# A change to a kernel

A Trainium2 kernel in raw Bass. Each change is traced through the code before it is run; then its result is given, and at the end why.

## The inputs

From the reference program:

~~~python
kernel_name = 'mk_gps_d1_gnn_r8_3eda02'
~~~

The reference program's inputs, by name, type and shape:

~~~text
x: float32 [6250, 256]
src: int32 [200000]
dst: int32 [200000]
L0_gnn_W: float32 [256, 256]
L0_gnn_att_src: float32 [8, 32]
L0_gnn_att_dst: float32 [8, 32]
L0_gnn_bias: float32 [256]
L0_mix_Wqkv: float32 [768, 256]
L0_mix_bqkv: float32 [768]
L0_mix_Wproj: float32 [256, 256]
L0_mix_bproj: float32 [256]
L0_mix_temperature: float32 [1, 8, 1, 1]
L0_ffn_gate_w: float32 [256, 16]
L0_ffn_gate_b: float32 [16]
L0_ffn_w1: float32 [16, 256, 512]
L0_ffn_b1: float32 [16, 512]
L0_ffn_w2: float32 [16, 512, 256]
L0_ffn_b2: float32 [16, 256]
L0_ffn_gamma: float32 [256]
L0_ffn_beta: float32 [256]
~~~

## The kernel

This version passes the check below. Parts that the changes do not touch are left out, as marked.

~~~python
from contextlib import ExitStack
import concourse.bass as bass
from concourse import mybir
F32 = mybir.dt.float32
BF16 = mybir.dt.bfloat16
I32 = mybir.dt.int32
U32 = mybir.dt.uint32
ALU = mybir.AluOpType
ACT = mybir.ActivationFunctionType
AXX = mybir.AxisListType.X
RMAX = bass.bass_isa.ReduceOp.max
P = 128
# ... lines 13 to 16 left out
C = D // H
# ... lines 18 to 21 left out
TILES_PER_CHUNK = 4
CHUNK = TILES_PER_CHUNK * P
CHUNKS = 392
STEPS = CHUNKS + BLOCKS - 1
# ... lines 26 to 47 left out
R = 4
# ... lines 49 to 59 left out
assert CHUNKS * CHUNK >= E and CHUNKS == OCT * (T - 1)
def wait(eng, sem, value):
    if isinstance(value, int) and value <= 0:
        return
    eng.wait_ge(sem, value)
# ... lines 65 to 70 left out
def ring(eng, count, slots, body):
    for j in range(slots):
        body(j, j)
    with eng.Fori(1, count // slots) as i:
        for j in range(slots):
            body(i * slots + j, j)
def ring_peeled(eng, count, slots, body):
    ring(eng, count - slots, slots, body)
    for j in range(slots):
        body(count - slots + j, j)
def moments(dve, mv, st):
    m, v = mv[:, :, 0], mv[:, :, 1]
    dve.tensor_tensor(m, st[:, :, 1], st[:, :, 4], ALU.subtract)
    dve.tensor_tensor(st[:, :, 0], st[:, :, 2], st[:, :, 5], ALU.add)
    dve.drain()
    dve.tensor_tensor(v, m, m, ALU.mult)
    dve.drain()
    dve.tensor_scalar(v, v, 0.25, None, ALU.mult)
    dve.tensor_tensor(m, st[:, :, 1], st[:, :, 4], ALU.add)
    dve.drain()
    dve.scalar_tensor_tensor(out=v, in0=st[:, :, 0], scalar=1.0 / D, in1=v, op0=ALU.mult, op1=ALU.add)
    dve.tensor_scalar(m, m, 0.5, None, ALU.mult)
    dve.drain()
def bcast_rows(ap, n):
    return ap.unsqueeze(0).broadcast_to([P, n])
def gps_layer(nc, x, src, dst, gnn_W, att_src, att_dst, gnn_bias, Wqkv, bqkv, Wproj, bproj, temperature,
              gate_w, gate_b, w1, b1, w2, b2, gamma, beta, out):
    top = ExitStack()
    def sb(name, shape, dt=F32, ctx=None):
        return (ctx or top).enter_context(nc.sbuf_tensor(name, shape, dt))
    def ps(name, shape, ctx):
        return ctx.enter_context(nc.psum_tensor(name, shape, F32))
    def sem(name, ctx=None):
        return (ctx or top).enter_context(nc.semaphore(name))
    with top:
        node_rows = nc.dram_tensor("node_rows", (T * P, ROW), F32).ap()
        qn_dram = nc.dram_tensor("qn_dram", (TQ * P, D), F32).ap()
        src_pad = nc.dram_tensor("src_pad", (CHUNKS, CHUNK), I32).ap()
        dst_pad = nc.dram_tensor("dst_pad", (CHUNKS, CHUNK), I32).ap()
        dst_bc = nc.dram_tensor("dst_bc", (4 * P, CHUNK), BF16).ap()
        slot_x = nc.dram_tensor("slot_x", ((SPARE + 1) * SLOT_ROWS, D), F32).ap()
        slot_y = nc.dram_tensor("slot_y", (SLOT_TILES * SLOT_ROWS, D), F32).ap()
        b1_cols = nc.dram_tensor("b1_cols", (NEXP, P, FF // P), F32).ap()
        resid = sb("resid", [P, T, D])
# ... lines 115 to 120 stand in the diff
        ident_bf = sb("ident_bf", [P, P], BF16)
        adm_parts = sb("adm_parts", [P, T, 3, 2 * H], BF16)
        b_gnn = sb("b_gnn", [P, D])
        acc = sb("acc", [P, T, ROW])
        early = ExitStack()
        wp_t = sb("wp_t", [P, 2, D], ctx=early)
        b_proj = sb("b_proj", [P, D], ctx=early)
        mix_w = sb("mix_w", [P, FCH, H, C], ctx=early)
        w_far = sb("w_far", [P, 2, P], ctx=early)
        w_lin = sb("w_lin", [P, 2, P], ctx=early)
        w_gram = sb("w_gram", [P, 2, P], ctx=early)
        k_col = sb("k_col", [P, 2], ctx=early)
        v_col = sb("v_col", [P, 2], ctx=early)
        c_col = sb("c_col", [P, 1], ctx=early)
        sel_sum = sb("sel_sum", [P, FEAT], ctx=early)
        sel_far = sb("sel_far", [P, P], ctx=early)
        head_ones = sb("head_ones", [P, P], ctx=early)
        W_Q = D + 2 * H
        HT = FEAT // 2
        GK = HT + 1
# ... lines 141 to 150 stand in the diff
        b_qkv = sb("b_qkv", [P, 3 * D], ctx=setup)
        ss_scale = sb("ss_scale", [P, 2 * H], ctx=setup)
        nrm_scale = sb("nrm_scale", [P, 2 * H], ctx=setup)
        mv = sb("mv", [P, T, 2], ctx=setup)
        rstd = sb("rstd", [P, T], ctx=setup)
        nmr = sb("nmr", [P, T], ctx=setup)
        a_s = sb("a_s", [P, T, H], ctx=setup)
        meet = sb("meet", [P, FCH + 1, C], ctx=setup)
        tg_sb = [sb(f"tg_sb{i}", [P, GK + P + 1], ctx=setup) for i in range(2)]
        with ExitStack() as c:
            raw = sb("raw", [P, 6, D], ctx=c)
            raw_w = sb("raw_w", [P, 2, D], ctx=c)
            raw_p = sb("raw_p", [P, 2, D], ctx=c)
            gw_t = sb("gw_t", [P, 2, D], ctx=c)
            att_bd = sb("att_bd", [P, 2, 2 * H], ctx=c)
            zrow = sb("zrow", [P, D], ctx=c)
            temp_b = sb("temp_b", [P, H], ctx=c)
            pad_i = sb("pad_i", [P, CHUNK], I32, ctx=c)
            pad_s = sb("pad_s", [P, CHUNK], I32, ctx=c)
            iota_i = sb("iota_i", [P, P], I32, ctx=c)
            iota_ci = sb("iota_ci", [P, 1], I32, ctx=c)
            b1_raw = sb("b1_raw", [NEXP * FF // P, P], ctx=c)
            b1_t = sb("b1_t", [P, NEXP * FF // P], ctx=c)
            st6 = sb("st6", [P, T, 6], ctx=c)
            once = sb("once", [P, 2 * C], ctx=c)
            p_meet = ps("s1_pmeet", [P, 512], c)
            pt = [ps(f"s1_pt{i}", [P, 512], c) for i in range(2)]
            pw = ps("s1_pw", [P, 512], c)
            x_zeroed = sem("x_zeroed", c)
            x_in = [sem(f"x_in{i}", c) for i in range(4)]
            x_rest_in = sem("x_rest_in", c)
            w_in = sem("w_in", c)
            b_in = sem("b_in", c)
            att_zeroed = sem("att_zeroed", c)
            att_in = sem("att_in", c)
            pads_set = sem("pads_set", c)
            scratch_out = sem("scratch_out", c)
            ident_ready = sem("ident_ready", c)
            turned = sem("turned", c)
            copied = sem("copied", c)
            b1_out = sem("b1_out", c)
            watt_ready = sem("watt_ready", c)
            iotas = sem("iotas", c)
            var_ready = sem("var_ready", c)
# ... lines 195 to 207 left out
            def _(sp):
# ... lines 209 to 222 left out
                    for k, a in enumerate((att_src, att_dst)):
                        sp.dma_start(att_bd[p0:p0 + C, h // 4, k * H + h:k * H + h + 1],
                                     a[h:h + 1, :].rearrange("a c -> c a")).then_inc(att_in, 16)
                sp.wait_ge(pads_set, 3)
                full = E // CHUNK
                rest = E - full * CHUNK
                for lst, pad, pads in ((src, src_pad, pad_s), (dst, dst_pad, pad_i)):
                    sp.dma_start(pad[0:full, :], lst[0:full * CHUNK].rearrange("(a b) -> a b", b=CHUNK)).then_inc(scratch_out, 16)
                    sp.dma_start(pad[full:full + 1, 0:rest], lst[full * CHUNK:E].unsqueeze(0)).then_inc(scratch_out, 16)
                    sp.dma_start(pad[full:full + 1, rest:CHUNK], pads[0:1, 0:CHUNK - rest]).then_inc(scratch_out, 16)
                    sp.dma_start(pad[full + 1:CHUNKS, :], pads[0:CHUNKS - full - 1, :]).then_inc(scratch_out, 16)
                sp.dma_start(slot_x[SPARE * SLOT_ROWS:(SPARE + 1) * SLOT_ROWS, :].rearrange("(t p) f -> p t f", p=P),
                             zrow[:].unsqueeze(1).broadcast_to([P, SLOT_ROWS // P, D])).then_inc(scratch_out, 16)
                for t in range(T, TQ):
                    sp.dma_start(qn_dram[t * P:(t + 1) * P, :], zrow[:]).then_inc(scratch_out, 16)
                sp.wait_ge(scratch_out, (9 + TQ - T) * 16)
                sp.wait_ge(copied, len(turns) + 1)
                sp.dma_start(b1_cols.rearrange("e p c -> p e c"), b1_t[:].rearrange("p (e c) -> p e c", e=NEXP)).then_inc(b1_out, 16)
                sp.wait_ge(b1_out, 16)
            @block.gpsimd
            def _(pool):
                pool.memset(ident[:], 0.0)
                pool.memset(ones[:], 1.0)
                pool.memset(valid[:], 1.0)
                pool.iota(iota_i[:], [[1, P]], base=0, channel_multiplier=0)
                pool.iota(iota_ci[:], [[1, 1]], base=0, channel_multiplier=1).then_inc(iotas, 1)
                pool.drain()
                pool.affine_select(out=ident[:], in_=ident[:], compare_op=ALU.not_equal, fill=1.0, base=0,
                                   pattern=[[-1, P]], channel_multiplier=1).then_inc(ident_ready, 1)
                pool.affine_select(out=valid[:], in_=valid[:], compare_op=ALU.is_ge, fill=0.0, base=N - 1,
                                   pattern=[[-P, T]], channel_multiplier=-1)
                for ap, vec, n in ((b_qkv, bqkv, 3 * D), (b_proj, bproj, D), (b_gnn, gnn_bias, D)):
                    pool.dma_start(ap[:], bcast_rows(vec, n)).then_inc(b_in, 16)
                pool.dma_start(temp_b[:], bcast_rows(temperature.rearrange("a h b c -> (a h b c)"), H)).then_inc(b_in, 16)
            @block.vector
            def _(dve):
                dve.memset(resid[:, NFULL:T, :], 0.0).then_inc(x_zeroed, 1)
                dve.memset(att_bd[:], 0.0).then_inc(att_zeroed, 1)
                dve.memset(pad_s[:], 0).then_inc(pads_set, 1)
                dve.memset(pad_i[:], PAD_DST).then_inc(pads_set, 1)
                dve.memset(zrow[:], 0.0).then_inc(pads_set, 1)
                dve.memset(ss_scale[:, 0:H], SCALE * SCALE)
                dve.memset(ss_scale[:, H:2 * H], 1.0)
                dve.memset(nrm_scale[:, H:2 * H], SCALE)
                dve.wait_ge(iotas, 1)
# ... lines 268 to 273 stand in the diff
                    dve.tensor_reduce(once[:, half * C:(half + 1) * C], ident[:].rearrange("p (j i) -> p i j", i=C), AXX, ALU.add)
                dve.memset(head_ones[:], 0.0)
                dve.memset(c_col[:], SCALE ** 4 * C_COEF)
                dve.drain()
                for j in range(HALF):
                    dve.memset(head_ones[j * C:(j + 1) * C, j * C:(j + 1) * C], 1.0)
                base = once[:, 0:1]
                dve.tensor_tensor(sel_sum[:].rearrange("p (d i) -> p d i", i=C), once[:, 0:C].unsqueeze(1).broadcast_to([P, DIAGS - 1, C]),
                                  bass.AP(base.tensor, base.offset, [[base.ap[0][0], P], [1, DIAGS - 1], [1, C]]), ALU.add).then_inc(sel_built, 1)
                id4 = ident[:].rearrange("p (j a b) -> p j a b", j=HALF, a=2)
                far4 = sel_far[:].rearrange("p (j a b) -> p j a b", j=HALF, a=2)
                for a in range(2):
                    dve.tensor_tensor(far4[:, :, a, :], id4[:, :, 0, :], id4[:, :, 1, :], ALU.add)
                dve.tensor_tensor(meet[:, FCH, :], once[:, 0:C], once[:, DIAGS - 1:DIAGS - 1 + C], ALU.add)
                for t in range(T):
                    if t % (NFULL // 4) == 0 and t < NFULL:
                        dve.wait_ge(x_in[t // (NFULL // 4)], 16)
                    if t == NFULL:
                        dve.wait_ge(x_rest_in, 16)
                    dve.bn_stats(st6[:, t, :], resid[:, t, :])
                dve.drain()
                moments(dve, mv, st6)
                dve.tensor_scalar(rstd[:], mv[:, :, 1], LN_EPS, None, ALU.add).then_inc(var_ready, 1)
                dve.wait_ge(std_ready, 1)
                dve.reciprocal(rstd[:], rstd[:])
                dve.drain()
                dve.scalar_tensor_tensor(out=nmr[:], in0=mv[:, :, 0], scalar=-1.0, in1=rstd[:], op0=ALU.mult, op1=ALU.mult)
                dve.wait_ge(b_in, 4 * 16)
                dve.tensor_scalar(nrm_scale[:, 0:H], temp_b[:], SCALE * SCALE, None, ALU.mult)
                dve.wait_ge(meet_turned, 1)
                dve.tensor_copy(meet[:, 0:FCH, :], p_meet[:, 0:FCH * C].rearrange("p (m i) -> p m i", i=C))
                dve.drain()
                dve.tensor_scalar(meet[0:C, 0, :], meet[0:C, 0, :], -0.5, None, ALU.mult)
            @block.tensor
            def _(pe):
                pe.wait_ge(ident_ready, 1)
                pe.wait_ge(sel_built, 1)
                for m in range(FCH):
                    mm = pe.transpose(p_meet[:, m * C:(m + 1) * C], sel_sum[0:C, m * P:(m + 1) * P], ident[0:C, 0:C])
                mm.then_inc(meet_turned, 1)
                pe.wait_ge(w_in, 5 * 16)
                for n, (a, _) in enumerate(turns):
                    if n >= 2:
                        pe.wait_ge(copied, n - 1)
                    pe.transpose(pt[n % 2][:, 0:P], a, ident[:]).then_inc(turned, 1)
# ... lines 319 to 346 left out
        with ExitStack() as c:
# ... lines 348 to 375 left out
            ones_set = sem("ones_set", c)
# ... lines 377 to 399 left out
            def _(act):
                def normalise(t, s):
                    act.activation(xn[s][:], resid[:, bass.ds(t, 1), :].rearrange("p a f -> p (a f)"), ACT.Identity,
                                   bias=nmr[:, bass.ds(t, 1)], scale=rstd[:, bass.ds(t, 1)]).then_inc(xn_ready, 1)
                def take_xt(t, s):
                    act.wait_ge(xt_in_psum, t + 1)
                    wait(act, projected, t - 1)
                    act.copy(xt[s][:], p_t[:, 0:D].rearrange("p (a b) -> p a b", a=2)).then_inc(xt_ready, 1)
                def body(t, s):
                    act.wait_ge(projected, t + 1)
                    wait(act, row_out[s], (t - s) * 8)
# ... lines 411 to 414 left out
                    act.activation(sq[:], qk[s][:], ACT.Square).then_inc(squared, 1)
# ... lines 416 to 421 left out
                    wait(act, summed, t - 1)
                    act.activation(vm[s][:], v[s][:], ACT.Copy, scale=mask[s][:])
                    act.wait_ge(k_ready, t + 1)
                    act.activation(km[s][:].rearrange("p (h e) -> p h e", h=H), kk[s][:, :, 0:C], ACT.Copy,
                                   scale=mask[s][:]).then_inc(masked, 1)
# ... lines 427 to 437 left out
            def _(pe):
# ... lines 439 to 443 left out
                def turn(t, s):
                    pe.wait_ge(xn_ready, t + 1)
                    wait(pe, xt_ready, t)
# ... lines 447 to 458 left out
                def body(t, s):
                    pe.wait_ge(xt_ready, t + 1)
                    wait(pe, row_ready, t)
                    wait(pe, qkv_taken, t)
# ... lines 463 to 489 left out
            def _(dve):
# ... lines 491 to 502 left out
                def body(t, s):
                    first = isinstance(t, int) and t == 0
                    dve.wait_ge(projected, t + 1)
                    wait(dve, masked, t - 1)
                    wait(dve, pool_feats, t - 1)
# ... lines 508 to 510 left out
                    if not first:
                        wait(dve, summed, t - 2)
# ... lines 513 to 531 left out
                    wait(dve, summed, t - 1)
# ... lines 533 to 556 left out
            def _(pool):
                def body(t, s):
                    pool.wait_ge(k_ready, t + 1)
                    wait(pool, q_out[s], (t - s) * 8)
                    pool.tensor_tensor(qst[s][:].rearrange("p (h e) -> p h e", h=H), qk[s][:, 0:D].rearrange("p (h e) -> p h e", h=H),
                                       inv[s][:, 0:H].unsqueeze(2).broadcast_to([P, H, C]), ALU.mult).then_inc(q_ready, 1)
                    wait(pool, summed, t - 1)
# ... lines 564 to 581 left out
        with ExitStack() as c:
            fd = sb("fd", [1, CHUNKS], I32, ctx=c)
            fdf = sb("fdf", [1, CHUNKS], ctx=c)
            ci = sb("ci", [1, CHUNKS], I32, ctx=c)
            cf = sb("cf", [1, CHUNKS], ctx=c)
            scol = sb("scol", [P, G4], ctx=c)
            cmp = sb("cmp", [P, G4, CHUNKS], ctx=c)
# ... lines 589 to 591 left out
            cidx = sb("cidx", [P, G4], I32, ctx=c)
            needcol = sb("needcol", [P, G4], ctx=c)
            d_rows = [sb(f"d_rows{i}", [P, CHUNK], I32, ctx=c) for i in range(G4)]
# ... lines 595 to 608 left out
            b_turned = sem("b_turned", c)
            rows_in = [sem(f"rows_in{i}", c) for i in range(G4)]
            rows_ready = sem("rows_ready", c)
            rows_turned = sem("rows_turned", c)
            lists_ready = sem("lists_ready", c)
            rows_taken = sem("rows_taken", c)
            dst_out = sem("dst_out", c)
            gmax_part = sem("gmax_part", c)
            gmax_ready = sem("gmax_ready", c)
            block = c.enter_context(nc.Block())
            @block.sync
            def _(sp):
                sp.dma_start(fd[:], dst_pad[:, 0:1].rearrange("c a -> a c"), allow_slow_non_contiguous=True).then_inc(first_in, 16)
                for g in range(G4):
                    sp.wait_ge(rows_taken, g + 1)
                    sp.dma_start(dst_bc[g * P:(g + 1) * P, :], d_bf[g][:]).then_inc(dst_out, 16)
                sp.wait_ge(dst_out, G4 * 16)
            @block.gpsimd
            def _(pool):
                pool.iota(ci[:], [[1, CHUNKS]], base=0, channel_multiplier=0).then_inc(chunk_nr, 1)
                pool.wait_ge(gmax_part, 1)
                pool.partition_all_reduce(gmax_all[:], gmax[:], P, RMAX).then_inc(gmax_ready, 1)
                pool.wait_ge(b_ready, 1)
                for g in range(G4):
                    pool.indirect_dma_start(d_rows[g][:], None, dst_pad, bass.IndirectOffsetOnAxis(ap=cidx[:, g:g + 1], axis=0)).then_inc(rows_in[g], 16)
            @block.vector
            def _(dve):
                dve.tensor_reduce(gmax[:], a_s[:].rearrange("p t h -> p h t"), AXX, ALU.max).then_inc(gmax_part, 1)
                dve.wait_ge(first_in, 16)
                dve.wait_ge(chunk_nr, 1)
                dve.tensor_scalar(fd[:], fd[:], P.bit_length() - 1, None, ALU.arith_shift_right)
                dve.tensor_copy(cf[:], ci[:])
                for g in range(G4):
                    dve.tensor_scalar(scol[:, g:g + 1], iota_col[:], float(g * P), None, ALU.add)
                dve.drain()
                dve.tensor_copy(fdf[:], fd[:])
                dve.drain()
                dve.tensor_tensor(fdf[:], fdf[:], cf[:], ALU.add).then_inc(g_ready, 1)
                dve.wait_ge(g_spread, 1)
                for g in range(G4):
                    dve.tensor_scalar(cmp[:, g, 1:CHUNKS], p_g[:, 1:CHUNKS], scol[:, g:g + 1], None, ALU.is_le)
                dve.drain()
                dve.tensor_reduce(ccol[:], cmp[:, :, 1:CHUNKS], AXX, ALU.add)
                dve.drain()
# ... lines 653 to 659 stand in the diff
                dve.tensor_tensor(shift[:], adm[:, :, 0:H], gmax_all[:].unsqueeze(1).broadcast_to([P, T, H]), ALU.add)
                dve.memset(acc[:], 0.0)
                dve.drain()
                dve.scalar_tensor_tensor(out=adm[:, :, H:2 * H], in0=shift[:], scalar=SLOPE, in1=shift[:], op0=ALU.mult, op1=ALU.max)
                dve.drain()
                for part in range(3):
                    dve.tensor_copy(adm_parts[:, :, part, :], adm[:])
                    dve.drain()
                    if part < 2:
                        dve.tensor_tensor(adm[:], adm[:], adm_parts[:, :, part, :], ALU.subtract)
                        dve.drain()
                dve.wait_ge(b_turned, 1)
                dve.tensor_scalar(blk_row, p_b[0:1, :], float(T - 1), None, ALU.min)
                dve.tensor_copy(need_row, p_need[C:C + 1, :])
                for g in range(G4):
                    dve.wait_ge(rows_in[g], 16)
                    wait(dve, rows_turned, g)
                    dve.drain()
                    dve.tensor_copy(d_f[:], d_rows[g][:])
                    dve.drain()
                    dve.tensor_scalar(d_f[:], d_f[:], b128[:, g:g + 1], float(P), ALU.subtract, ALU.min).then_inc(rows_ready, 1)
                    dve.drain()
                    dve.tensor_scalar(d_bf[g][:].rearrange("c (u p) -> c u p", u=TILES_PER_CHUNK),
                                      d_f[:].rearrange("c (p u) -> c u p", u=TILES_PER_CHUNK), -1.0, None, ALU.max).then_inc(rows_taken, 1)
                    dve.wait_ge(rows_turned, g + 1)
                    dve.tensor_scalar(dst_t[:, g * P:(g + 1) * P, :].rearrange("p s u -> p u s"), p_d[:].rearrange("p (u s) -> p u s", u=4),
                                      -1.0, None, ALU.max).then_inc(lists_ready, 1)
            @block.tensor
            def _(pe):
                pe.wait_ge(g_ready, 1)
                pe.matmul(p_g[:, 0:CHUNKS], ones[0:1, :], fdf[:], start=True, stop=True).then_inc(g_spread, 1)
                pe.wait_ge(b_ready, 1)
                for g in range(G4):
                    for bank, at, col in ((p_b, 0, bcol), (p_need, C, needcol)):
                        mm = pe.matmul(bank[at:at + 1, g * P:(g + 1) * P], col[:, g:g + 1], ident[:], start=True, stop=True)
                mm.then_inc(b_turned, 1)
                for g in range(G4):
                    pe.wait_ge(rows_ready, g + 1)
                    wait(pe, lists_ready, g)
                    d3 = d_f[:].rearrange("c (p u) -> c u p", u=TILES_PER_CHUNK)
                    for u in range(TILES_PER_CHUNK):
                        mm = pe.transpose(p_d[:, u * P:(u + 1) * P], d3[:, u, :], ident[:])
                    mm.then_inc(rows_turned, 1)
        setup.close()
        TC = TILES_PER_CHUNK
        with ExitStack() as c:
# ... lines 706 to 711 stand in the diff
            lg = [sb(f"lg{i}", [P, TC, H], ctx=c) for i in range(2)]
            qs = sb("qs", [P, GT4, D], ctx=c)
            q_t = [sb(f"q_t{i}", [P, GW], ctx=c) for i in range(2)]
            q_gram = [sb(f"q_gram{i}", [P, GW], ctx=c) for i in range(2)]
            r_norm = [sb(f"r_norm{i}", [P, GW], ctx=c) for i in range(2)]
            feat = [sb(f"qfeat{i}", [P, GW], ctx=c) for i in range(FR)]
            y_t = [sb(f"y_t{i}", [P, GW], ctx=c) for i in range(2)]
            p_m = [ps(f"p_m{i}", [P, 512], c) for i in range(2)]
            p_scr = [ps(f"p_scr{i}", [P, GW], c) for i in range(SCR)]
            p_y = ps("p_y", [P, GW], c)
            p_sp = [ps(f"p_sp{i}", [P, 512], c) for i in range(2)]
            q_in = sem("q_in", c)
            act_filled = sem("act_filled", c)
            act_freed = sem("act_freed", c)
            dve_filled = sem("dve_filled", c)
            dve_freed = sem("dve_freed", c)
            feat_used = sem("feat_used", c)
            y_summed = sem("y_summed", c)
            y_scaled = sem("y_scaled", c)
            idx_in = [sem(f"idx_in{i}", c) for i in range(R)]
            chunks_in = sem("chunks_in", c)
            gather_opened = sem("gather_opened", c)
            gathered = [sem(f"gathered{i}", c) for i in range(R)]
            sel_ready = sem("sel_ready", c)
            dst_in = [sem(f"dst_in{i}", c) for i in range(R)]
            sel_t_ready = sem("sel_t_ready", c)
            dst_spread = sem("dst_spread", c)
            logit_ready = sem("logit_ready", c)
            weight_ready = sem("weight_ready", c)
            msg_ready = sem("msg_ready", c)
            msg_summed = sem("msg_summed", c)
            acc_added = sem("acc_added", c)
            block = c.enter_context(nc.Block())
            def rounds(eng, body):
                for k in range(SPAN):
                    body(k, k, 0, None)
                with eng.Fori(1, GROUPS_Q) as i:
                    for k in range(SPAN):
                        body(i * SPAN + k, k, i, i - 1)
                for k in range(OCT):
                    body(GROUPS_Q * SPAN + k, k, None, GROUPS_Q - 1)
                with eng.Fori(GROUPS_Q * SPAN // OCT + 1, STEPS // OCT) as i:
                    for k in range(OCT):
                        body(i * OCT + k, k, None, None)
# ... lines 756 to 765 left out
            def bank_free(pe, n, name):
# ... lines 767 to 769 left out
                if old in by_act:
                    wait(pe, act_freed, act_count(n - back, old))
                else:
                    wait(pe, dve_freed, dve_count(n - back, old))
            def slot(name):
                return squared.index(name) % FR
            def slot_free(act, n, name):
                f = squared.index(name)
                old, back = (f - FR, 0) if f >= FR else (max(range(f, NF, FR)), 1)
                wait(act, feat_used, (n - back) * NF + (old + 1))
            def p_e(j):
                return p_sp[j % 2][:, 0:TC * 2 * H]
            def chunk_in(ch, j):
                return (ch - j) * (16 * TC // R) + 16 * TC
            @block.gpsimd
            def _(pool):
                def last_use(ch):
                    return pool.value_load(first_row[0:1, bass.ds(ch - (R - 1), 1)], min_val=1, max_val=STEPS)
                def body(ch, j, done):
                    if done is not None:
                        pool.wait_ge(msg_ready, done)
                    pool.wait_ge(idx_in[j], (ch - j) * (16 // R) + 16)
                    pool.sem_inc(gather_opened, 1)
                    for u in range(TC):
                        pool.indirect_dma_start(rows_g[:, j, u, :], None, node_rows,
                                                bass.IndirectOffsetOnAxis(ap=idx[j][:, u:u + 1], axis=0)).then_inc(gathered[j], 16)
                for j in range(R):
                    body(j, j, None)
                with pool.Fori(1, CHUNKS // R) as i:
                    done = [last_use(i * R + j) for j in range(R)]
                    for j in range(R):
                        body(i * R + j, j, done[j])
            @block.sync
            def _(sp):
                def fetch(ch, j):
                    sp.dma_start(idx[j][:], src_pad[bass.ds(ch, 1), :].rearrange("a (p u) -> (a p) u", u=TC)).then_inc(idx_in[j], 16)
                def arrived(ch, j):
                    sp.wait_ge(gathered[j], chunk_in(ch, j))
                    sp.sem_inc(chunks_in, 1)
                for j in range(R):
                    fetch(j, j)
                for j in range(R):
                    arrived(j, j)
                    fetch(R + j, j)
                with sp.Fori(1, CHUNKS // R - 1) as i:
                    for j in range(R):
                        arrived(i * R + j, j)
                        fetch(i * R + R + j, j)
                for j in range(R):
                    arrived(CHUNKS - R + j, j)
            @block.scalar
            def _(act):
                def load(n):
# ... lines 823 to 828 stand in the diff
                def take_norm(n, g):
                    act.wait_ge(act_filled, act_count(n, f"N{g}"))
                    act.activation(r_norm[g][:], bank(f"N{g}")[:], ACT.Identity, bias=c_col[:]).then_inc(act_freed, 1)
                def square(n, name):
                    act.wait_ge(act_filled, act_count(n, name))
                    slot_free(act, n, name)
                    act.activation(feat[slot(name)][:], bank(name)[:], ACT.Square).then_inc(act_freed, 1)
                def square_pairs(n, g, m):
                    for h in range(HALF):
                        square(n, f"P{g}{m}{h}")
                def query(n, k):
                    if k == 0:
                        take_queries(n, 0)
                        take_queries(n, 1)
                        load(n + 1)
                    elif k == 1:
                        square_pairs(n, 0, 0)
                    elif k == 2:
                        square_pairs(n, 0, 1)
                    elif k == 3:
                        take_norm(n, 0)
                    elif k == 4:
                        square_pairs(n, 0, 2)
                        take_norm(n, 1)
                    elif k == 5:
                        square_pairs(n, 0, 3)
                    elif k == 6:
                        square(n, "S0")
                    elif k in (7, 8):
                        square_pairs(n, 1, k - 7)
                    elif k in (10, 11):
                        square_pairs(n, 1, k - 8)
                    elif k == 12:
                        square(n, "S1")
                def body(s, k, n, last):
                    j = k % R
# ... lines 865 to 887 stand in the diff
                    dve.tensor_tensor(sel[j][:], iota_bf[:].unsqueeze(1).broadcast_to([P, TC, P]),
                                      d.unsqueeze(2).broadcast_to([P, TC, P]), ALU.is_equal).then_inc(sel_ready, 1)
                def block_of(s):
                    return dve.value_load(blk_row[0:1, bass.ds(s, 1)], min_val=0, max_val=T - 1)
                def accumulate(s, j, b):
                    a = acc[:, bass.ds(b, 1), :].rearrange("p a f -> p (a f)")
                    dve.wait_ge(msg_summed, s + 1)
                    dve.tensor_tensor(a, a, p_m[j % 2][:, 0:ROW], ALU.add).then_inc(acc_added, 1)
                def add_mix(n, t2):
                    dve.wait_ge(dve_filled, dve_count(n, f"O{t2}"))
                    r = resid[:, bass.ds(n * GT4 + 2 * t2, 2), :]
                    dve.tensor_tensor(r, r, bank(f"O{t2}")[:].rearrange("p (t f) -> p t f", t=2), ALU.add).then_inc(dve_freed, 1)
                    dve.drain()
                    dve.tensor_tensor(r, r, b_proj[:].unsqueeze(1).broadcast_to([P, 2, D]), ALU.add)
                def times_gram(n, g):
                    dve.wait_ge(dve_filled, dve_count(n, f"G{g}"))
                    dve.scalar_tensor_tensor(out=q_gram[g][:], in0=bank(f"G{g}")[:], scalar=k_col[:, g:g + 1], in1=q_t[g][:],
                                             op0=ALU.add, op1=ALU.mult).then_inc(dve_freed, 1)
                def invert_norm(n, g):
                    dve.wait_ge(act_freed, act_count(n, f"N{g}"))
                    dve.reciprocal(r_norm[g][:], r_norm[g][:])
                def scale_y(n, g):
                    dve.wait_ge(y_summed, n * 2 + (g + 1))
                    dve.scalar_tensor_tensor(out=y_t[g][:], in0=p_y[:], scalar=v_col[:, g:g + 1], in1=r_norm[g][:],
                                             op0=ALU.add, op1=ALU.mult).then_inc(y_scaled, 1)
                def query(k, n, last):
                    if last is not None and k == 0:
                        add_mix(last, 0)
                        if not (isinstance(last, int) and last == GROUPS_Q - 1):
                            add_mix(last, 1)
                    if n is None:
                        return
                    if k == 2:
                        times_gram(n, 0)
                    elif k == 3:
                        times_gram(n, 1)
                    elif k == 4:
                        invert_norm(n, 0)
                    elif k == 5:
                        invert_norm(n, 1)
                    elif k == 9:
                        scale_y(n, 0)
                    elif k == 14:
                        scale_y(n, 1)
                def body(s, k, n, last):
                    j = k % R
                    if not (isinstance(s, int) and s < 2):
                        b = block_of(s - 2)
                    need = dve.value_load(need_row[0:1, bass.ds(s, 1)], min_val=1, max_val=CHUNKS)
                    slot = (need - 1) & (R - 1)
                    j1 = (j + 1) % R
                    select(s + 1, j1)
                    dve.wait_ge(chunks_in, need)
                    dve.wait_ge(dst_spread, s + 1)
                    g3 = rows_g[:, bass.ds(slot, 1), :, :].rearrange("p a u f -> p (a u) f")
                    pe3 = p_e(j).rearrange("p (u a) -> p u a", u=TC)
                    l = lg[j % 2]
                    dve.tensor_tensor(l[:], g3[:, :, D:ROW], pe3[:, :, 0:H], ALU.add)
                    dve.drain()
                    dve.scalar_tensor_tensor(out=l[:], in0=l[:], scalar=SLOPE, in1=l[:], op0=ALU.mult, op1=ALU.max)
                    dve.drain()
                    dve.tensor_tensor(l[:], l[:], pe3[:, :, H:2 * H], ALU.subtract).then_inc(logit_ready, 1)
                    if not (isinstance(s, int) and s < 2):
                        accumulate(s - 2, j - 2, b)
                    query(k, n, last)
# ... lines 953 to 961 stand in the diff
                for s in (STEPS - 2, STEPS - 1):
                    dve.drain()
                    accumulate(s, s % R, block_of(s))
                dve.drain()
            @block.tensor
            def _(pe):
                def block_of(s):
                    return pe.value_load(blk_row[0:1, bass.ds(s, 1)], min_val=0, max_val=T - 1)
                def spread(s, j, b):
                    wait(pe, logit_ready, s - 1)
                    pe.wait_ge(sel_t_ready, s + 1)
                    for u in range(TC):
                        for part in range(3):
                            mm = pe.matmul(p_e(j)[:, u * 2 * H:(u + 1) * 2 * H], sel_t[j][:, u * P:(u + 1) * P],
                                           adm_parts[:, bass.ds(b, 1), part, :].rearrange("p a f -> p (a f)"), start=(part == 0), stop=(part == 2))
                    mm.then_inc(dst_spread, 1)
                def aggregate(s, j):
                    wait(pe, acc_added, s - 1)
                    pe.wait_ge(msg_ready, s + 1)
                    pe.wait_ge(sel_ready, s + 1)
                    for u in range(TC):
                        mm = pe.matmul(p_m[j % 2][:, 0:ROW], sel[j][:, u, :], msg[j % 2][:, u, :], start=(u == 0), stop=(u == TC - 1))
                    mm.then_inc(msg_summed, 1)
                def turn_queries(n, g):
                    if g == 0:
                        pe.wait_ge(q_in, n * 16 + 16)
                    bank_free(pe, n, f"T{g}")
                    for t in range(GT4):
                        mm = pe.transpose(bank(f"T{g}")[:, t * P:(t + 1) * P], qs[:, t, g * P:(g + 1) * P], ident[:])
                    mm.then_inc(act_filled, 1)
                def sum_pairs(n, g, m):
                    pe.wait_ge(act_freed, act_count(n, f"T{g}"))
                    for h in range(HALF):
                        name = f"P{g}{m}{h}"
                        rows = slice(h * C, (h + 1) * C)
                        bank_free(pe, n, name)
                        pe.matmul(bank(name)[:], sel_sum[rows, m * P:(m + 1) * P], q_t[g][rows, :], start=True, stop=True).then_inc(act_filled, 1)
                def weigh(n, g, m):
                    if m == 0:
                        wait(pe, y_scaled, n * 2 + g)
                    for h in range(HALF):
                        name = f"P{g}{m}{h}"
                        pe.wait_ge(act_freed, act_count(n, name))
                        pe.matmul(p_y[h * C:(h + 1) * C, :], mix_w[:, m, g * HALF + h, :], feat[slot(name)][:], start=(m == 0), stop=False,
# ... lines 1006 to 1085 left out
        early.close()
# ... lines 1087 to 1090 left out
        places = sb("places", [P, 2, T], I32, ctx=late)
        y_places = sb("y_places", [P, 2, T], I32, ctx=late)
        exp_row = sb("exp_row", [1, P], I32, ctx=late)
        tile_row = sb("tile_row", [1, P], I32, ctx=late)
        g_b = sb("g_b", [P, D], ctx=late)
        be_b = sb("be_b", [P, D], ctx=late)
        with ExitStack() as c:
# ... lines 1098 to 1120 left out
            offs_i = sb("offs_i", [1, NEXP], I32, ctx=c)
            ti = sb("ti", [P, NEXP], I32, ctx=c)
# ... lines 1123 to 1172 left out
            def _(dve):
                def scale(ph):
# ... lines 1175 to 1177 left out
                def residual(ph):
# ... lines 1179 to 1185 left out
                    if ph + AHEAD < PHASES:
                        scale(ph + AHEAD)
# ... lines 1188 to 1203 left out
                for ph in range(AHEAD):
                    scale(ph)
# ... lines 1206 to 1212 left out
                def choose(ph):
# ... lines 1214 to 1227 left out
                    for k in range(2):
                        dve.tensor_tensor(oh[k][:, span, :], idf[:, span, k:k + 1].broadcast_to([P, TP, NEXP]),
                                          iota_row[:, 0:NEXP].unsqueeze(1).broadcast_to([P, TP, NEXP]), ALU.is_equal)
# ... lines 1231 to 1287 left out
                dve.tensor_tensor(used[:], ends[:, NEXP - 1:NEXP], iota_col[:], ALU.is_gt)
                dve.drain()
                dve.tensor_scalar(ecmp[:], base[:], iota_col[:], None, ALU.is_le)
# ... lines 1291 to 1298 left out
                dve.scalar_tensor_tensor(out=begin[:], in0=begin[:], scalar=float(SPARE), in1=iota_col[:], op0=ALU.subtract, op1=ALU.add)
# ... lines 1300 to 1325 left out
            def _(act):
                def body(u, s):
                    act.wait_ge(x_turned, u + 1)
                    wait(act, logits, u - 1)
# ... lines 1330 to 1339 left out
            def _(pe):
                def turn(u, s):
                    pe.wait_ge(xl_ready, 2 * u + 2)
                    wait(pe, xt_ready, u - 1)
# ... lines 1344 to 1347 left out
                def gate(u, s):
                    pe.wait_ge(xt_ready, u + 1)
                    if u % (TP // 2) == 0:
                        wait(pe, logits_taken, u // (TP // 2) - 1)
# ... lines 1352 to 1358 left out
                def rank(ph):
                    pe.wait_ge(tri_ready, 1)
                    pe.wait_ge(cnt_ready, ph + 1)
                    wait(pe, places_ready, ph - 1)
                    c2 = cnt[:].rearrange("p t e -> p (t e)")
                    pe.matmul(p_r[ph % 2][:, 0:PC], tri[:], c2, start=True, stop=True)
                    pe.matmul(p_r[ph % 2][:, PC:2 * PC], ones[:], c2, start=True, stop=True).then_inc(ranked, 1)
# ... lines 1366 to 1380 left out
            def _(pool):
                pool.affine_select(out=tri[:], in_=ones[:], compare_op=ALU.is_ge, fill=0.0, base=-1,
                                   pattern=[[1, P]], channel_multiplier=-1).then_inc(tri_ready, 1)
                def bias(ph):
# ... lines 1385 to 1388 left out
                for ph in range(AHEAD):
                    bias(ph)
                for ph in range(PHASES):
                    if ph + AHEAD < PHASES:
                        bias(ph + AHEAD)
# ... lines 1394 to 1400 left out
        with ExitStack() as c:
# ... lines 1402 to 1427 left out
            def _(sp):
                def body(t, s):
                    e = sp.value_load(exp_row[0:1, bass.ds(t, 1)], min_val=0, max_val=NEXP - 1)
                    q = sp.value_load(tile_row[0:1, bass.ds(t, 1)], min_val=0, max_val=SPARE)
                    wait(sp, x_turned, t - WR + 1)
                    sp.dma_start(xs[s][:], slot_x[bass.ts(q, SLOT_ROWS), :].rearrange("(p a) f -> p a f", a=HALVES)).then_inc(x_in[s], 16)
                    wait(sp, y_ready, t - WR + 1)
# ... lines 1435 to 1442 left out
            def _(pe):
                def turn(t, s):
                    pe.wait_ge(x_in[s], (t - s) * (16 // WR) + 16)
                    wait(pe, xt_ready, t)
# ... lines 1447 to 1451 left out
                def first(t, s):
                    pe.wait_ge(w_in[s], w_loaded(t, s))
                    pe.wait_ge(xt_ready, t + 1)
                    wait(pe, ht_ready, t - 1)
# ... lines 1456 to 1460 left out
                def second(t, s):
                    pe.wait_ge(ht_ready, t + 1)
                    wait(pe, y_ready, t - 1)
# ... lines 1464 to 1478 left out
            def _(act):
                def body(t, s):
                    act.wait_ge(hidden, t + 1)
                    act.wait_ge(w_in[s], w_loaded(t, s))
                    wait(act, y_in_psum, t - 1)
                    for m in range(KF):
                        a = act.activation(ht[s % 2][:, m, :], p_h[s % 2][:, m * SLOT_ROWS:(m + 1) * SLOT_ROWS], ACT.Relu, bias=ba[s][:, m:m + 1])
# ... lines 1486 to 1488 left out
            def _(dve):
                def turned(t, s):
                    dve.wait_ge(x_turned, t + 1)
                    wait(dve, hidden, t - 1)
                    dve.tensor_copy(xst[s % 2][:].rearrange("p k r -> p (k r)"), p_x[:]).then_inc(xt_ready, 1)
                def body(t, s):
# ... lines 1495 to 1498 left out
                    wait(dve, y_out[s % 2], (t - s % 2) * 8)
# ... lines 1500 to 1512 left out
        with ExitStack() as c:
# ... lines 1514 to 1528 left out
            def _(pool):
                for t in range(BLOCKS):
                    wait(pool, ya_used, t - YR + 1)
# ... lines 1532 to 1606 left out
~~~

## The check

Each version is built for the chip and then run in the instruction-level simulator with its race detector on. The run must end, and the outputs must be finite and agree with the reference within bounds. A version can fail by a data race, a semaphore race, a deadlock, NaN or inf, wrong values, a read of memory that it has not written, or a refusal by the build. The simulator fills memory that was never written with NaN and refuses most reads of bytes that still belong to an earlier tile.

## Change 1, to the kernel above

~~~diff
--- before.py
+++ after.py
@@ -115,6 +115,7 @@
         ident = sb("ident", [P, P])
         iota_row = sb("iota_row", [P, P])
         iota_col = sb("iota_col", [P, 1])
+        iota_neg = sb("iota_neg", [P, 1])
         ones = sb("ones", [P, P])
         valid = sb("valid", [P, T])
         iota_bf = sb("iota_bf", [P, P], BF16)
@@ -141,10 +142,10 @@
         G4 = 4
         SP_ = G4 * P
         dst_t = sb("dst_t", [P, SP_, TILES_PER_CHUNK], BF16, ctx=early)
-        tables = sb("tables", [C + 1, SP_], I32, ctx=early)
+        tables = sb("tables", [2 * C + 1, SP_], I32, ctx=early)
         blk_row = tables[0:1, :]
         need_row = tables[C:C + 1, :]
-        first_row = sb("first_row", [1, CHUNKS], I32, ctx=early)
+        first_row = tables[2 * C:2 * C + 1, 0:CHUNKS]
         setup = ExitStack()
         adm = sb("adm", [P, T, 2 * H], ctx=setup)
         w_cat = sb("w_cat", [P, 2, 2 * D + 2 * D + 2 * H], ctx=setup)
@@ -268,6 +269,7 @@
                 dve.tensor_copy(iota_row[:], iota_i[:])
                 dve.tensor_copy(iota_bf[:], iota_i[:])
                 dve.tensor_copy(iota_col[:], iota_ci[:])
+                dve.tensor_scalar(iota_neg[:], iota_ci[:], -1.0, None, ALU.mult)
                 dve.wait_ge(ident_ready, 1)
                 dve.tensor_copy(ident_bf[:], ident[:])
                 for half in range(2):
@@ -653,7 +655,7 @@
                 dve.tensor_copy(cidx[:], ccol[:])
                 dve.tensor_tensor(bcol[:], scol[:], ccol[:], ALU.subtract)
                 dve.tensor_scalar(needcol[:], ccol[:], 1.0, None, ALU.add)
-                dve.tensor_copy(first_row[:], fdf[:])
+                dve.tensor_copy(first_row, fdf[:])
                 dve.drain()
                 dve.tensor_scalar(b128[:], bcol[:], float(P), None, ALU.mult).then_inc(b_ready, 1)
                 dve.wait_ge(gmax_ready, 1)
@@ -706,6 +708,7 @@
             idx = [sb(f"idx{i}", [P, TC], I32, ctx=c) for i in range(R)]
             rows_g = sb("rows_g", [P, R, TC, ROW], ctx=c)
             msg = [sb(f"msg{i}", [P, TC, ROW], ctx=c) for i in range(2)]
+            apart = sb("apart", [P, TC * P], BF16, ctx=c)
             dst_all = [sb(f"dst_all{i}", [P, TC * P], BF16, ctx=c) for i in range(R)]
             sel = [sb(f"sel{i}", [P, TC, P], ctx=c) for i in range(R)]
             sel_t = [sb(f"sel_t{i}", [P, TC * P], BF16, ctx=c) for i in range(R)]
@@ -823,6 +826,11 @@
                     act.dma_start(qs[:], qn_dram[bass.ts(n, GW), :].rearrange("(t p) f -> p t f", p=P)).then_inc(q_in, 16)
                 def load_dst(s, j):
                     act.dma_start(dst_all[j][:], dst_bc[bass.ds(s, 1), :].broadcast_to([P, TC * P])).then_inc(dst_in[j], 16)
+                def select_turned(s, j):
+                    act.wait_ge(dst_in[j], (s - j) * (16 // R) + 16)
+                    act.activation(apart[:], dst_all[j][:], ACT.Square, bias=iota_neg[:])
+                    wait(act, dst_spread, s - R + 1)
+                    act.activation(sel_t[j][:], apart[:], ACT.Relu, bias=ones[:, 0:1], scale=-1.0).then_inc(sel_t_ready, 1)
                 def take_queries(n, g):
                     act.wait_ge(act_filled, act_count(n, f"T{g}"))
                     act.copy(q_t[g][:], bank(f"T{g}")[:]).then_inc(act_freed, 1)
@@ -865,23 +873,21 @@
                     wait(act, msg_summed, s - 1)
                     act.wait_ge(logit_ready, s + 1)
                     act.activation(msg[j % 2][:, :, D:ROW], lg[j % 2][:], ACT.Exp).then_inc(weight_ready, 1)
-                    act.wait_ge(sel_t_ready, s + 1)
                     load_dst(s + R, j)
+                    select_turned(s + 3, (j + 3) % R)
                     if n is not None:
                         query(n, k)
                 load(0)
                 for j in range(R):
                     load_dst(j, j)
+                for j in range(3):
+                    select_turned(j, j)
                 rounds(act, body)
                 for j in range(R):
                     act.wait_ge(dst_in[j], (STEPS // R + 1) * 16)
                 act.wait_ge(q_in, (GROUPS_Q + 1) * 16)
             @block.vector
             def _(dve):
-                def select_turned(s, j):
-                    dve.wait_ge(dst_in[j], (s - j) * (16 // R) + 16)
-                    wait(dve, dst_spread, s - R + 1)
-                    dve.tensor_scalar(sel_t[j][:], dst_all[j][:], iota_col[:], None, ALU.is_equal).then_inc(sel_t_ready, 1)
                 def select(s, j):
                     wait(dve, msg_summed, s - R + 1)
                     d = dst_t[:, bass.ds(s, 1), :].rearrange("p s u -> p (s u)")
@@ -953,9 +959,6 @@
                     dve.wait_ge(weight_ready, s + 1)
                     m4 = msg[j % 2][:, :, 0:D].rearrange("p u (h e) -> p u h e", h=H)
                     dve.tensor_tensor(m4, g3[:, :, 0:D].rearrange("p u (h e) -> p u h e", h=H), msg[j % 2][:, :, D:ROW].unsqueeze(3).broadcast_to([P, TC, H, C]), ALU.mult).then_inc(msg_ready, 1)
-                    select_turned(s + 3, (j + 3) % R)
-                for j in range(3):
-                    select_turned(j, j)
                 select(0, 0)
                 rounds(dve, body)
                 dve.wait_ge(dst_spread, STEPS + 2)
~~~

### Trace

1. The diff, hunk by hunk.
- New SBUF tensor `iota_neg` [128, 1] fp32 in the top stack.
- `tables` grows from 33 to 65 partitions (C = 32, as D = 2P and H = 2·HALF·… give `HALF` blocks of C over 128 partitions); `first_row` becomes the view `tables[64:65, 0:392]`.
- Setup VectorE: `iota_neg = iota_ci * -1.0`.
- `tensor_copy(first_row, fdf[:])` now writes partition 64 from partition 0.
- New `apart` [128, 512] bf16, one buffer.
- `select_turned` on ScalarE: waits `dst_in[j]`, Square into `apart`, waits `dst_spread`, Relu from `apart` into `sel_t[j]`, increments `sel_t_ready`.
- ScalarE `body`: `act.wait_ge(sel_t_ready, s + 1)` removed, `select_turned(s + 3, ...)` added after `load_dst`, three prologue calls added.
- VectorE `select_turned`, its call and its prologue removed, with waits on `dst_in[j]` and `dst_spread`.

2. Value of C. `att_bd[p0:p0 + C, h // 4, ...]` puts four heads in 128 partitions, so C = 32. The `first_row` view then starts at partition 64, the first partition of the third quadrant. The copy has one input on one partition and one output on one partition, the same form as `tensor_copy(need_row, p_need[C:C + 1, :])` except for the partition shift. It has a single SBUF input, so the two-input quadrant hang does not apply. Whether the builder accepts a shift from partition 0 to 64 is not printed; both starts are multiples of 32. `pool.value_load(first_row[0:1, bass.ds(ch - (R - 1), 1)])` slices the view: ch runs 4 to 391, index 1 to 388, inside 392 columns. The write is in the previous block, before the read.

3. Space. `first_row` gave up 392 × 4 = 1568 bytes per partition; `tables` keeps 2048 bytes per partition; `apart` adds 1024 and `iota_neg` 4 plus padding. The net change is negative in the edge phase.

4. `iota_neg`. It is written after `dve.wait_ge(iotas, 1)`, which covers `iota_ci`. No neighbouring VectorE instruction touches `iota_neg`. Its first reader is the Square several blocks later. `ones[:, 0:1]` is written by `pool.memset(ones[:], 1.0)` in setup, fp32, a legal pointer bias.

5. Arithmetic. `dst_all` holds integers from -1 to 128 (`ALU.min` with 128, `ALU.max` with -1). Square gives (d − p)²: 0 when d = p, at least 1 otherwise, also after rounding to bf16. Relu(1 − that) is 1 or 0, the same matrix as `is_equal`. Values agree provided the Relu reads the finished Square output.

6. Is the Relu ordered behind the Square? The lines are:
`act.activation(apart[:], dst_all[j][:], ACT.Square, bias=iota_neg[:])`
`wait(act, dst_spread, s - R + 1)`
`act.activation(sel_t[j][:], apart[:], ACT.Relu, ...)`
The Square carries no `then_inc`, and no `act.drain()` follows it. For the prologue calls s = 0, 1, 2 the wait value is −3, −2, −1, and for the call with s = 3 it is 0; `wait` returns without emitting anything for an int ≤ 0. So in `select_turned(0, 0)` the two activations stand back to back, the second reading all 512 columns the first writes. On later trips, for instance s = 103, the wait is `dst_spread >= 100`, a count raised by TensorE's `spread`, which says nothing about completion of the Square on ScalarE. The Trainium skill, "VectorE: DVE Perf Modes", reports that a same-engine read after write with no semaphore sees stale data, names a ScalarE result used by the next op among its cases, and says the compiler treats such a pair as needing a semaphore. The removed VectorE form was one instruction and had no intermediate. This is a read-after-write on `apart` that nothing orders, met at the first prologue call.

7. Reuse of `apart`. The Square of call s + 1 overwrites `apart`, which the Relu of call s reads. In the prologue only `act.wait_ge(dst_in[1], 16)` lies between them; nothing waits on `sel_t_ready`. This write-after-read is a second unordered pair, met one call later.

8. The removed `act.wait_ge(sel_t_ready, s + 1)`. It held `load_dst(s + R, j)` until the reader of `dst_all[j]` for step s had completed. The reader is now the Square of `select_turned(s, j)`, issued three bodies earlier (or in the prologue for s = 0, 1, 2). In body 0 the DMA into `dst_all[0]` follows `act.wait_ge(logit_ready, 1)`. VectorE raises `logit_ready` after `dve.wait_ge(dst_spread, s + 1)`; TensorE raises `dst_spread` after `pe.wait_ge(sel_t_ready, s + 1)`; the Relu of step s raises that count. The chain therefore reaches the completion of the Relu of step s, which was issued after the Square. The Trainium skill, "PSUM — Partial Sum Buffer", calls the ScalarE queue strict FIFO; with that, the chain through `logit_ready` covers the overwrite.

9. `dst_in[j]` counts. `select_turned(3, 3)` in body 0 waits for 16, raised by the prologue `load_dst(3, 3)`. `select_turned(4, 0)` in body 1 waits for 4 × 4 + 16 = 32, the second DMA on slot 0, issued in body 0. The third DMA on slot 0 is issued in body 4, after that wait in the same stream. One DMA per semaphore is in flight at a time, and the wait value is exact. The final `(STEPS // R + 1) * 16` is unchanged.

10. Overwrite of `sel_t[j]`. The call for step s + 3 waits for `dst_spread >= s`, meaning spread s − 1, the earlier reader of slot (s + 3) % 4, has completed. Body s has already passed `logit_ready >= s + 1`, which implies `dst_spread >= s + 1`, so the wait is met at once and the slot is free.

11. Deadlock? Spread of step s + 3 or lower needs `sel_t_ready`, now produced in ScalarE body s before `query(n, k)`. The closing `dve.wait_ge(dst_spread, STEPS + 2)` indicates TensorE spreads two steps ahead: spread s + 2 needs `select_turned(s + 2)`, issued in ScalarE body s − 1 after `logit_ready >= s` and `msg_summed >= s − 2`, both from earlier steps. Previously it came at the end of VectorE body s − 1, itself behind `weight_ready` from ScalarE body s − 1, so production moves no later. The total stays 3 + STEPS increments. The TensorE body is left out, so its exact lookahead is not traced.

12. Weighing. Steps 3, 4, 5, 8, 9, 10 and 11 close; step 2 leaves a small chance of refusal for the partition-64 view. The pair in step 6 is unordered on every schedule and arrives at `select_turned(0, 0)`, with step 7 behind it. The run is expected to stop on a data race on `apart` between the Square and the Relu.

Verdict before the run: it fails with a data race (chance of passing: 14 in 100).

### Result

The version failed with a data race.

~~~text
RaceCondition: Single-core race (core 0)
READ(apart) without proper synchronization with prior op WRITE(apart) which is Activation instruction #483, but this READ is only synchronized with Activation instructions through #477.
Prior Instruction I-1506 : ACT Activation wait:S[dst_in0]>=16 out=[dt.bfloat16@apart_set:[[512, 128], [1, 512]]] in=[dt.bfloat16@dst_all0_set:[[512, 128], [1, 512]], dt.float32@iota_neg_set:[[1, 128], [1, 1]], 1, 0] func=ActivationFunctionType.Square 
Current Instruction I-1507 : ACT Activation out=[dt.bfloat16@sel_t0_set:[[512, 128], [1, 512]]] in=[dt.bfloat16@apart_set:[[512, 128], [1, 512]], dt.float32@ones_set:[[128, 128], [1, 1]], -1, 0] func=ActivationFunctionType.Relu  update:S[sel_t_ready]++1
~~~

## Trying a fix

Step 6 found it: I-1506 is the Square that writes `apart`, Activation instruction #483, and I-1507 is the Relu of `select_turned(0, 0)`, ordered only through #477. A drain between them supplies completion; one before the Square also covers the reuse in step 7.

~~~diff
--- before.py
+++ after.py
@@ -829,5 +829,7 @@
                 def select_turned(s, j):
                     act.wait_ge(dst_in[j], (s - j) * (16 // R) + 16)
+                    act.drain()
                     act.activation(apart[:], dst_all[j][:], ACT.Square, bias=iota_neg[:])
+                    act.drain()
                     wait(act, dst_spread, s - R + 1)
                     act.activation(sel_t[j][:], apart[:], ACT.Relu, bias=ones[:, 0:1], scale=-1.0).then_inc(sel_t_ready, 1)
~~~

The second drain completes the Square before the Relu reads `apart`; the first completes the preceding Relu before `apart` is overwritten. No count or space changes, and no drain waits for another engine's progress. The handshake through `sel_t_ready` and `logit_ready` keeps its counts. The remaining risk is a fault later in the run that the early stop hid, such as the dropped wait before `load_dst` or the partition-64 view of `first_row`. Chance of passing: 85 in 100.

The patched version passed the check.

The run confirms that the two drains suffice for the check, and that nothing behind the early stop fails it; the patched version was not run on a chip. The second drain cures the fault of the message. The first was never left out alone, so its need is not proven; `wait(act, sel_t_ready, s)` before the Square would order that reuse too. Given up is overlap between the Square and the ScalarE work on either side.

## Why change 1 failed

The deciding rule comes from the message and from the Trainium skill, "VectorE: DVE Perf Modes": queue order does not make a same-engine read after write safe. Before the change, one VectorE `is_equal` went straight from `dst_all[j]` to `sel_t[j]`, so there was no intermediate to order.

Harm on a chip is likely: the page measured stale reads between consecutive VectorE ops and for a ScalarE accumulator output used as `scale`. For the stream read of `apart` this is an inference, as neither version was run on a chip.

The trace in hindsight. Step 6 decided it; its wait values −3, −2, −1, 0 recount correctly. Step 1's derivation of C was garbled; step 2 took C = 32 from `h // 4`, with D, H and `p0` left out. The result settles step 2's doubt: the partition-64 view built. Step 7's write-after-read on `apart` was never reported: the run stopped before it, and the patched version drains ahead of the Square, so no run shows whether the check would reject that reuse. Step 8 leaned on FIFO order for completion; the drain between the Square and the Relu now orders it explicitly. Step 11 inferred TensorE's lookahead from the closing `dve.wait_ge(dst_spread, STEPS + 2)`, as the TensorE body is left out; the patched version ended.

To carry over. When one instruction is replaced by two on the same engine through a scratch buffer in raw Bass, check for a drain or a completion semaphore between the writer and the reader, and check what orders the reader before the next overwrite. A wait on another engine's count that does not depend on the writer, or a helper wait that vanishes for values ≤ 0, does not order them.
